# A change to a kernel

A Trainium2 kernel in raw Bass. Each change is traced through the code before it is run; then its result is given, and at the end why.

## The kernel

This version passes the check below. Parts that the changes do not touch are left out, as marked.

~~~python
from contextlib import ExitStack
import concourse.bass as bass
from concourse import mybir
F32 = mybir.dt.float32
F16 = mybir.dt.float16
I32 = mybir.dt.int32
U16 = mybir.dt.uint16
BF16 = mybir.dt.bfloat16
ALU = mybir.AluOpType
ACT = mybir.ActivationFunctionType
AX = mybir.AxisListType
P = 128
BK = 64
HALF = 16
H1, H2 = 13, 8
HG = 6
BB = 30
GS = 10
GROUPS = BB // GS
# ... lines 20 to 26 stand in the diff
    return bass.ds(start, size)
def wait(eng, sem, value):
    if isinstance(value, int) and value <= 0:
        return
    eng.wait_ge(sem, value)
def build(nc, a, out):
    N, D = a["x"].shape
    E = a["src"].shape[0]
    HID = a["L0_ffn_w1"].shape[1]
    T = -(-N // P)
    TAIL = N - (T - 1) * P
    NB = 2 * T
    KD = D // P
    KF = HID // P
    HEADS, HC = 8, 32
# ... lines 42 to 45 left out
    G = -(-E // (P * BB))
# ... lines 47 to 50 left out
    UNITS = GC // 2
    STEPS = PR * UNITS
    CAP = 2 * STEPS
# ... lines 54 to 63 stand in the diff
    NW = 26
    FOUR = 4
    NQ = -(-T // FOUR)
    MIX = NQ + 1
    SPILL = 2
# ... lines 69 to 75 stand in the diff
        sems = {}
        def S(name):
            if name not in sems:
                sems[name] = ctx.enter_context(nc.semaphore(name))
# ... lines 80 to 86 stand in the diff
            for m in shape[1:]:
                n *= m
            width = n if dt in (F32, I32) else -(-n // 2)
            assert at + width <= AW, (at, shape)
            flat = arena_a[0:shape[0], at:at + width]
            if dt != F32:
                flat = flat.bitcast(dt)
# ... lines 94 to 97 left out
        class Region:
            def __init__(self, at):
                self.at = at
            def take(self, shape, dt=F32):
                t = place_at(self.at, shape, dt)
                n = 1
                for m in shape[1:]:
                    n *= m
                self.at += n if dt in (F32, I32) else -(-n // 2)
                return t
        base = sb("base", [P, T * D])
        side = sb("side", [P, T * D])
        spare = T * D - GS * P
        r1 = Region(0)
        raw = r1.take([P, 4, SLOTS])
        bkt = r1.take([P, SLOTS], BF16)
        MIXED = r1.at
# ... lines 115 to 130 left out
        diag = r1.take([P, NB])
        rankf = r1.take([P, GROUPS * NB], F16)
        stage_rec = r1.take([P, 2, GC * 4])
# ... lines 134 to 139 stand in the diff
        wlow = r2.take([P, KD, D])
        whigh = r2.take([P, KD, D])
        att_rows = r2.take([P, 2, D])
# ... lines 143 to 149 stand in the diff
        keyf = r2.take([P, 4, T])
        cand = r2.take([P, 15])
        cnt = r2.take([P, 15])
        thr = r2.take([P, 2, 5])
        mask = r2.take([P, T])
        assert r2.at <= SORTED
# ... lines 156 to 162 stand in the diff
        lg_prod = r2.take([P, 2, D])
        fh = r2.take([P, KF, P])
        lead = {"base": 0, "side": 0}
        def lead_take(where, shape, dt=F32):
            n = 1
            for m in shape[1:]:
                n *= m
            width = n if dt in (F32, I32) else -(-n // 2)
            at = lead[where]
            lead[where] = at + width
            assert lead[where] <= spare
            flat = (base if where == "base" else side)[0:shape[0], at:at + width]
            if dt != F32:
                flat = flat.bitcast(dt)
            if len(shape) == 2:
                return flat
            names = "abcd"[:len(shape) - 1]
            return flat.rearrange(f"p ({' '.join(names)}) -> p {' '.join(names)}", **dict(zip(names, shape[1:])))
# ... lines 181 to 202 left out
        ddi = lead_take("base", [P, G], I32)
        dlo = lead_take("base", [P, G], I32)
# ... lines 205 to 211 stand in the diff
        bqkv = lead_take("side", [P, 3 * D])
        wkv = lead_take("side", [P, KD, 2 * D])
        wq = lead_take("side", [P, KD, D])
# ... lines 215 to 218 left out
        free = ht[:, :, :, :, :].rearrange("p a k u n -> p (a k u n)")
        rest = free[:, 0:2 * D]
        part = free[:, 2 * D:3 * D].bitcast(BF16)
# ... lines 222 to 228 left out
        atm = lead_take("base", [P, KD, D])
# ... lines 230 to 286 stand in the diff
        const_1_5 = sb("const_1_5", [P, 1])
# ... lines 288 to 293 left out
        bank = [ctx.enter_context(nc.psum_tensor(f"bank{i}", [P, 512], F32)) for i in range(8)]
# ... lines 295 to 311 left out
        def parity(a, par):
            return a % 2 if isinstance(a, int) else par
        def tiles_of(a):
# ... lines 315 to 343 stand in the diff
            return v.rearrange("(t p) d -> p t d", p=P)
# ... lines 345 to 348 left out
        def _(sp):
            sp.wait_ge(S("raw_padded"), 3)
            for k, name in ((0, "src"), (3, "dst"), (1, "edge_weight"), (2, "edge_weight_n2")):
# ... lines 352 to 354 left out
                with nc.allow_non_contiguous_dma(reason="the few edges beyond whole columns"):
                    sp.dma_start(dst[:, 0:FULL], v[0:FULL * P].rearrange("(p t) -> p t", p=P)).then_inc(sem, 16)
                    sp.dma_start(dst[0:REST, FULL:FULL + 1], v[FULL * P:E].rearrange("(p t) -> p t", t=1)).then_inc(sem, 16)
            sp.dma_start(wqkv[:, :, :], a["L0_mix_w_qkv"].rearrange("(k p) n -> p k n", p=P)).then_inc(S("qkv_loaded"), 16)
            sp.dma_start(bqkv[:, :], a["L0_mix_b_qkv"].rearrange("(o n) -> o n", o=1).to_broadcast([P, 3 * D])).then_inc(S("qkv_loaded"), 16)
            def load_x(a, par):
                wait(sp, S("xn_ready"), a - 1)
                sp.sem_inc(S("sp_tick"), 1)
# ... lines 363 to 367 left out
            def store_xn(a):
                sp.wait_ge(S("xn_ready"), a + 1)
                sp.sem_inc(S("sp_tick"), 1)
                if tiles_of(a) == 1:
                    sp.dma_start(tail_rows(xn_dram), xs[0:TAIL, 0, :]).then_inc(S("xn_stored"), 16)
                else:
                    sp.dma_start(quad_rows(xn_dram, a), xs[:, :, :]).then_inc(S("xn_stored"), 16)
            load_x(0, 0)
            sp.dma_start(b2m, a["L0_mix_b2"].rearrange("(o n) -> o n", o=1).to_broadcast([P, D])).then_inc(S("b2_loaded"), 16)
            sp.dma_start(b2f, a["L0_ffn_b2"].rearrange("(o n) -> o n", o=1).to_broadcast([P, D])).then_inc(S("b2_loaded"), 16)
            load_x(1, 1)
            cols = dict(reason="biases by partition")
            sp.dma_start(att_mlp[:, :], a["L0_gnn_att_vec_mlp"].rearrange("d o -> o d").to_broadcast([P, D])).then_inc(S("w_loaded"), 16)
            sp.dma_start(br[:, :], a["L0_ffn_br"].rearrange("(o n) -> o n", o=1).to_broadcast([P, 1])).then_inc(S("w_loaded"), 16)
# ... lines 382 to 403 left out
            def load_mix(a, par):
                wait(sp, S("l3_ready"), a - 1)
                sp.sem_inc(S("sp_tick"), 1)
                one = tiles_of(a) == 1
# ... lines 408 to 411 left out
                wait(sp, S("mix_sum"), a)
                sp.sem_inc(S("sp_tick"), 1)
                wait(sp, S("mxt_done"), 2 * a)
                sp.sem_inc(S("sp_tick"), 1)
                if one:
                    sp.dma_start(xs[0:TAIL, 0, :], tail_rows(xn_dram)).then_inc(S("mix_loaded"), 16)
                else:
                    sp.dma_start(xs[:, :, :], quad_rows(xn_dram, a)).then_inc(S("mix_loaded"), 16)
# ... lines 420 to 425 left out
            for k, name in enumerate(("L0_gnn_att_vec_low", "L0_gnn_att_vec_high")):
                sp.dma_start(att_rows[:, k, :], a[name].rearrange("d o -> o d").to_broadcast([P, D])).then_inc(S("rows_loaded"), 16)
# ... lines 428 to 457 stand in the diff
                sp.dma_start(out[t0 * P:full * P, :].rearrange("(t p) d -> p t d", p=P),
# ... lines 459 to 462 left out
        def _(pool):
            def const(ins):
                ins.then_inc(S("const"), 1)
            pool.memset(raw[:, 0, :].bitcast(I32)[:, FULL:SLOTS], NB * BK).then_inc(S("raw_padded"), 1)
            pool.memset(raw[:, 3, :].bitcast(I32)[:, FULL:SLOTS], 0).then_inc(S("raw_padded"), 1)
# ... lines 468 to 495 left out
            def piece(ins):
# ... lines 497 to 515 left out
            def scatter(g, par):
                pool.wait_ge(S("rec_staged"), g + 1)
                pool.sem_inc(S("pool_tick"), 1)
                pool.wait_ge(S("idx_ready"), g + 1)
                pool.sem_inc(S("pool_tick"), 1)
                for u in range(UNITS):
                    pool.indirect_dma_start(
                        rec_dram, bass.IndirectOffsetOnAxis(ap=idx[0:PR, par, u:u + 1], axis=0),
                        stage_rec[0:PR, par, u * 8:(u + 1) * 8], None).then_inc(S(f"scattered{par}"), 16)
# ... lines 525 to 546 stand in the diff
        @block.vector
        def _(dve):
            chain = [0]
            def step(ins, do_wait=True):
                chain[0] += 1
                ins.then_inc(S("dve_step"), 1)
                if do_wait:
                    dve.wait_ge(S("dve_step"), chain[0])
# ... lines 555 to 562 left out
            for half in range(2):
                c0, n = half * SLOTS // 2, SLOTS // 2 // HG
                for k, (o, w) in enumerate(((oh1, H1), (oh2, H2))):
                    ov = o.rearrange("p (g h j) -> p g h j", h=w, j=HG)[:, half * n:(half + 1) * n]
                    for v in range(w):
                        dve.tensor_scalar(ov[:, :, v, :], h12[:, k, c0:c0 + n * HG].rearrange("p (g j) -> p g j", j=HG), float(v), None,
                                          ALU.is_equal).then_inc(S("digits_ready"), 1)
# ... lines 570 to 578 left out
            step(dve.tensor_scalar(neg98[:, :], ident[:, NB:NB + 1], -1.0, None, ALU.mult), False)
            step(dve.tensor_copy(bkt[:, :], digit[:, 0, :]), False)
# ... lines 581 to 587 stand in the diff
            prod4 = prod[:, :, :].rearrange("p (s j) b -> p s j b", s=GROUPS)
            same4 = same[:, :, :].rearrange("p (s j) k -> p s j k", s=GROUPS)
# ... lines 590 to 596 left out
            def find_ties(g):
                b = bkt3[:, ds(g * GROUPS, GROUPS), :]
                dve.tensor_tensor(same4, b.unsqueeze(3).to_broadcast([P, GROUPS, GS, GS]),
                                  b.unsqueeze(2).to_broadcast([P, GROUPS, GS, GS]), ALU.is_equal).then_inc(S("same_set"), 1)
# ... lines 601 to 608 left out
            def place(g, par):
# ... lines 610 to 612 left out
                with nc.allow_low_precision(reason="whole numbers below 2 ** 13, one of a bucket's and at most nine ties"):
                    dve.tensor_tensor(prod[:, :, 0:H], prod[:, :, 0:H], prod[:, :, H:2 * H], ALU.add).then_inc(S("prod_half"), 1)
                    dve.wait_ge(S("prod_half"), g + 1)
                    dve.tensor_reduce(posi[:, :], prod[:, :, 0:H], AX.X, ALU.add).then_inc(S("pos_set"), 1)
                dve.wait_ge(S("pos_set"), g + 1)
                dve.tensor_scalar(gci[:, :], posi[:, :], GC - 1, None, ALU.bitwise_and).then_inc(S("cell_set"), 1)
# ... lines 619 to 621 left out
                if isinstance(g, int) and g == G - 1:
                    step(dve.tensor_tensor(p32[:, par, :], posi[:, :], gci[:, :], ALU.subtract))
                    dve.tensor_tensor(p32[:, par, :], p32[:, par, :], pad_off[:, :], ALU.add).then_inc(S("pos_ready"), 1)
# ... lines 625 to 698 left out
            def mix_out(a, par):
# ... lines 700 to 709 left out
                dve.tensor_tensor(xl[:, par, 0:m, :], side[:, ds(FOUR * a * D, m * D)].rearrange("p (t d) -> p t d", d=D),
                                  att_mlp[:, :].unsqueeze(1).to_broadcast([P, m, D]), ALU.mult).then_inc(S("l3_prod"), 1)
                dve.wait_ge(S("l3_prod"), a + 1)
                dve.tensor_reduce(l3[:, ds(FOUR * a, m)], xl[:, par, 0:m, :], AX.X, ALU.add).then_inc(S("l3_ready"), 1)
            def slot(g, par, kv, ln, post, mix, mixed):
                more = not isinstance(g, int) or g + 1 < G
                first = isinstance(g, int) and g == 0
# ... lines 717 to 732 left out
                if is_batch(g):
                    cells(g)
# ... lines 735 to 740 stand in the diff
                    ln_moments(ln, 1 - par)
# ... lines 742 to 795 left out
            def fold_w1():
                dve.wait_ge(S("w1p_done"), 1)
# ... lines 798 to 803 stand in the diff
                    wv = wqkv[:, k, :].rearrange("p (h s c) -> p h s c", h=HEADS, s=3)[:, :, 1:3, :]
                    mk = wmean[:, k * 16:(k + 1) * 16].rearrange("p (h s) -> p h s", s=2)
                    step(dve.tensor_reduce(mk, wv, AX.X, ALU.add))
# ... lines 807 to 812 left out
                dve.sem_inc(S("wkv_ready"), 1)
# ... lines 814 to 821 left out
            dve.tensor_reduce(hcnt[0:M, :, :].rearrange("p b k -> p (b k)"), hsel[0:M, :, :], AX.X, ALU.add).then_inc(S("hist_split"), 1)
# ... lines 823 to 831 left out
            dve.tensor_scalar(diag[0:NB, :], ident[0:NB, 0:NB], lpo[0:NB, 0:1], None, ALU.mult).then_inc(S("diag_ready"), 1)
# ... lines 833 to 836 left out
            dve.tensor_tensor_scan(incl[0:NR, :], runs_all[0:NR, :], ones_f[0:NR, 0:G], 0.0, ALU.add, ALU.mult).then_inc(S("totals_ready"), 1)
# ... lines 838 to 856 left out
            dve.sem_inc(S("bkv_ready"), 1)
# ... lines 858 to 860 left out
            dve.scalar_tensor_tensor(delta[0:NR, :], excl[0:NR, :], gstart[0:NR, 0:1], lposs[0:NR, :],
                                     ALU.add, ALU.subtract).then_inc(S("delta_ready"), 1)
            step(dve.tensor_copy(pclip[:, :], bank[6][0:1, 128:128 + NR]))
# ... lines 864 to 905 stand in the diff
                    ins.then_inc(S("pa"), 1)
                    dve.wait_ge(S("pa"), n0 + k)
                if isinstance(i, int) and i == 0:
# ... lines 909 to 919 left out
                dve.tensor_reduce(sg[:, 5, 0:1], sg[:, 3, :], AX.X, ALU.min).then_inc(S("att_in"), 1)
# ... lines 921 to 933 left out
                dve.sem_inc(S("dve_tick"), 1)
# ... lines 935 to 938 left out
                dve.tensor_scalar(nri[:, 1:2], nri[:, 0:1], -1.0, float(0x5F3759DF), ALU.mult, ALU.add).then_inc(S("x1_guess"), 1)
            def post_b(i):
                dve.wait_ge(S("x1_rs"), i + 1)
                wait(dve, S("xt_psum"), i)
                dve.tensor_scalar(x2n[:, :], x1[:, :], mv[:, 0:1], nr[:, 4:5], ALU.subtract, ALU.mult).then_inc(S("x2_ready"), 1)
# ... lines 944 to 948 left out
                dve.tensor_scalar(wall[:, ds(i, 1)], nr[:, 5:6], br[:, 0:1], None, ALU.add).then_inc(S("w_ready"), 1)
                dve.wait_ge(S("w_ready"), i + 1)
# ... lines 951 to 968 stand in the diff
            step(dve.tensor_copy(wkey[:, 0:T - 1], wall[:, 0:T - 1]))
            dve.wait_ge(S("w_masked"), 1)
            wb = wkey[:, :].bitcast(I32)
# ... lines 972 to 980 left out
            for part in range(2):
                key = keyf[:, 0 if part == 0 else 2, :]
                for r in range(4):
# ... lines 984 to 987 left out
                    dve.tensor_reduce(cnt[:, :], cmpb[:, :, :], AX.X, ALU.add).then_inc(S("cnt_ready"), 1)
# ... lines 989 to 1027 left out
        def _(act):
            def quotients(g, s, par):
# ... lines 1030 to 1036 left out
                flat = quot.rearrange("p j q -> p (j q)")
# ... lines 1038 to 1086 left out
            def slot(g, par, kv, ln, post, mix, mixed):
                more = not isinstance(g, int) or g + 1 < G
                pairs = pairs_of(kv) if kv is not None else pairs_of(mix) if mix is not None else ()
                done, ready = ("xt_done", "xt_ready") if kv is not None else ("mxt_done", "mxt_ready")
# ... lines 1091 to 1128 left out
            def gelu(i, part):
                act.wait_ge(S("f1_psum"), 2 * i + part + 1)
                for f in range(part * KF // 2, (part + 1) * KF // 2):
# ... lines 1132 to 1138 stand in the diff
                    ins = act.activation(aggt[:, k, :, :].rearrange("p v (h n) -> p v h n", h=2),
                                         bank[2][:, k * D:(k + 1) * D].rearrange("p (h v n) -> p v h n", h=2, v=2), ACT.Copy)
                ins.then_inc(S("aggt_ready"), 1)
                act.wait_ge(S("lh_psum"), i)
                wait(act, S("lh_used"), i - 1)
# ... lines 1144 to 1165 left out
            def scale_y(a):
                act.wait_ge(S("y_psum"), a + 1)
                act.wait_ge(S("w_ready"), a + 1)
                act.activation(side[:, ds(a * D, D)], bank[7][:, 0:D], ACT.Copy, scale=wall[:, ds(a, 1)]).then_inc(S("y_ready"), 1)
            def stage(i, here, before1, before2, before3):
                if before1:
                    sums(i)
# ... lines 1173 to 1179 stand in the diff
                if not here:
                    scale_y(i - 3)
                    gelu(i - 2, 0)
                    newton(i)
                    gelu(i - 2, 1)
                    return
                if before1:
                    newton(i)
                if before3:
                    scale_y(i - 3)
                if before2:
                    gelu(i - 2, 0)
                    gelu(i - 2, 1)
# ... lines 1193 to 1206 left out
        def _(pe):
            def mm(out_, lhsT, rhs, start, stop, **kw):
                return pe.matmul(out_, lhsT, rhs, start=start, stop=stop, **kw)
            def ranks(g):
                pe.wait_ge(S("oh_ready"), g + 1)
                wait(pe, S("idx_ready"), g - 1)
# ... lines 1213 to 1225 left out
            for g in range(G):
                if g % (G // 2) == 0:
                    pe.wait_ge(S("digits_ready"), (H1 + H2) * (1 + g // (G // 2)))
# ... lines 1229 to 1239 left out
            mm(bank[6][0:NR, 32:32 + G], before_f[0:NR, 0:NR], runs[0:NR, :], True, True).then_inc(S("lpos_ready"), 1)
            pe.wait_ge(S("diag_ready"), 1)
            ranks(0)
            pe.wait_ge(S("totals_ready"), 1)
            mm(bank[6][0:NR, 64:65], before_f[0:NR, 0:NR], incl[0:NR, G - 1:G], True, True)
# ... lines 1245 to 1250 stand in the diff
                sv = steps[:, :].rearrange("p (u q) -> p u q", u=UNITS)
                dg = dig[:, :, :].rearrange("p g c -> p (g c)")
# ... lines 1253 to 1255 left out
            def permute(g, s, par):
                pe.wait_ge(S("quot_ready"), GROUPS * g + s + 1)
                pe.wait_ge(S("cellrec_ready"), GROUPS * g + s + 1)
                if s == 0:
                    wait(pe, S("rec_staged"), g)
                moved = bank[1][:, par * P:(par + 1) * P]
                for j in range(GS):
                    ins = mm(moved, quots[s][:, j, :], cellrec[:, s * GS + j, :], s == 0 and j == 0, s == GROUPS - 1 and j == GS - 1,
                             skip_group_check=True)
# ... lines 1265 to 1269 left out
            def transposes(a, pr, n, done, ready):
                wait(pe, S(ready), 2 * a + pr)
# ... lines 1272 to 1274 left out
                ins.then_inc(S(done), 1)
            def kv_product(a, t):
                pr, u = t // 2, t % 2
                pe.wait_ge(S("xt_ready"), 2 * a + pr + 1)
                wait(pe, S("kn_ready"), FOUR * a - FOUR + t + 1)
                wait(pe, S("v_copied"), FOUR * a - FOUR + t + 1)
# ... lines 1281 to 1285 left out
            def add_kv(a, t, n=P):
                pe.wait_ge(S("kn_ready"), FOUR * a + t + 1)
                pe.wait_ge(S("v_copied"), FOUR * a + t + 1)
# ... lines 1289 to 1342 left out
            def slot(g, par, kv, ln, post, mix, mixed):
                more = not isinstance(g, int) or g + 1 < G
# ... lines 1345 to 1390 left out
                if more and not (isinstance(g, int) and g == 0):
                    ranks(g + 1)
# ... lines 1393 to 1409 stand in the diff
                        ins = mm(bank[4 + part][:, (f % 4) * P:(f % 4 + 1) * P], w1f[:, k, f * P:(f + 1) * P], x2t[:, k, :],
                                 k == 0, k == KD - 1)
                return ins
            def down(lo, hi):
                for f in range(lo, hi):
# ... lines 1415 to 1422 stand in the diff
                        for h in range(2):
                            ins = pe.transpose(bank[2][:, k * D + h * P:k * D + (h + 1) * P], agg[:, h, k * P:(k + 1) * P], ident[:, :])
                    ins.then_inc(S("at_psum"), 1)
                if before3:
                    wait(pe, S("y_ready"), i - 3)
                    mm(bank[7][:, 0:D], ones_b[0:65, :], b2f3[0:65, :], True, False)
                    pe.wait_ge(S("fh_ready"), (i - 2) * KF)
                if before2:
                    pe.wait_ge(S("x2_ready"), i - 1)
                    for k in range(KD):
                        ins = pe.transpose(bank[6][:, k * P:(k + 1) * P], x2n[:, k * P:(k + 1) * P], ident[:, :])
                    ins.then_inc(S("xt_psum"), 1)
                if before1:
                    if isinstance(i, int) and i == 1:
                        pe.wait_ge(S("ffn_loaded"), 16 * 4)
                    pe.wait_ge(S("aggt_ready"), i)
                    wait(pe, S("lh_ready"), i - 1)
                    for v, w in enumerate((wlow, whigh)):
                        for k in range(KD):
                            ins = mm(bank[3][:, v * D:(v + 1) * D], aggt[:, k, v, :], w[:, k, :], k == 0, k == KD - 1)
# ... lines 1443 to 1449 stand in the diff
                    pe.wait_ge(S("x2t_ready"), i - 1)
                    for part in range(2):
# ... lines 1452 to 1459 stand in the diff
            def down_bias(a):
                wait(pe, S("y_ready"), a)
# ... lines 1462 to 1487 left out
            mm(bank[0][:, 200:201], ones_f[:, :], kc[:, 1:2], True, True).then_inc(S("eq_done"), 1)
# ... lines 1489 to 1508 left out
~~~

## The check

Each version is built for the chip and then run in the instruction-level simulator with its race detector on. The run must end, and the outputs must be finite and agree with the reference within bounds. A version can fail by a data race, a semaphore race, a deadlock, NaN or inf, wrong values, a read of memory that it has not written, or a refusal by the build. The simulator fills memory that was never written with NaN and refuses most reads of bytes that still belong to an earlier tile.

## Change 1, to the kernel above

~~~diff
--- before.py
+++ after.py
@@ -20,7 +20,8 @@
 GC = 32
 OFF = 2016
 GR = 32
-RR = 64
+VIS = 5
+NBUF = 4
 EPS = 1e-5
 SENTINEL = -3.0e38
 def ds(start, size):
@@ -54,10 +55,11 @@
     CHUNKS = G * STEPS
     NT = NB + 1
     NR = H1 * H2
-    COLS = 2 * -(-(E + NB * G) // (2 * P))
-    CBITS = (COLS - 1).bit_length()
-    SEL = 12
+    COLS = 4 * -(-(E + NB * G) // (4 * P))
+    CBITS = COLS.bit_length()
+    BOTH = 2 * VIS
     NG = -(-COLS // HALF)
+    QUADS = COLS // 4
     SCAT = 16 * UNITS
     KEEP = max(1, int(0.5 * N)) - 1
     Q = T // 2
@@ -69,7 +71,7 @@
     OUT = ((0, 4), (4, 10), (10, 18), (18, 26), (26, 34), (34, 42), (42, 49))
     assert D == 256 and HID == 1024 and T == 49 and NB < NT <= NR and G % 2 == 0 and G == 28
     assert BB * P + NB <= PR * GC and T == FOUR * (NQ - 1) + 1 and G == 2 * MIX and BB * P + NB - OFF <= 2048 and OFF % GC == 0 and BB % HG == 0 and FULL < SLOTS
-    assert CHUNKS * 2 < 2 ** 17 and 3 * CBITS < 31 and GR > 4 and NG * HALF * P // 2 <= CHUNKS and (COLS - GR) % 2 == 0 and (NB * BK) // (BK * H2) < H1
+    assert CHUNKS * 2 < 2 ** 17 and 2 * CBITS <= 24 and GR == 32 and BOTH == 10 and 8 * P >= COLS and NG * HALF >= COLS + BOTH and NG * HALF * P // 2 <= CHUNKS and COLS % 4 == 0 and (NB * BK) // (BK * H2) < H1
     xn_dram = nc.dram_tensor("xn_rows", (N, D), F32).ap()
     rec_dram = nc.dram_tensor("sorted_records", (CHUNKS, 8), F32).ap()
     with ExitStack() as ctx:
@@ -80,7 +82,7 @@
             return sems[name]
         def sb(name, shape, dt=F32):
             return ctx.enter_context(nc.sbuf_tensor(name, shape, dt))
-        AW = 24300
+        AW = 26000
         arena_a = sb("arena", [P, AW])
         def place_at(at, shape, dt=F32):
             n = 1
@@ -134,6 +136,33 @@
         quots = [base[:, spare:T * D].rearrange("p (j q) -> p j q", q=P), side[:, spare:T * D].rearrange("p (j q) -> p j q", q=P),
                  r1.take([P, GS, P])]
         iota_q = r1.take([P, STEPS], U16)
+        iota32 = r1.take([P, P])
+        earlier = r1.take([P, GS, GS], BF16)
+        before_f = r1.take([P, P])
+        qiota = r1.take([P, UNITS], I32)
+        lpo = r1.take([P, G])
+        lq = r1.take([P, G])
+        dig = r1.take([P, G, 2], BF16)
+        same = r1.take([P, BB, GS], BF16)
+        posi = r1.take([P, BB], I32)
+        gci = r1.take([P, BB], I32)
+        p32 = r1.take([P, 2, BB])
+        dtmp = r1.take([P, UNITS])
+        idx = r1.take([P, 2, UNITS], I32)
+        wmean = r1.take([P, 2 * KD * HEADS])
+        bmean = r1.take([P, 2 * HEADS])
+        att_mlp = r1.take([P, D])
+        st4 = r1.take([P, FOUR, 6])
+        mv4 = r1.take([P, FOUR, 2])
+        sd4 = r1.take([P, 2, FOUR])
+        kvs = r1.take([P, 3, FOUR, 2 * HEADS])
+        rvs = r1.take([P, FOUR, 2 * HEADS])
+        rkv = r1.take([P, FOUR, HEADS])
+        off = r1.take([P, GC])
+        pad_off = r1.take([P, BB])
+        r2 = Region(0)
+        rring = r2.take([P, NG * HALF, 4])
+        assert r2.at <= MIXED
         r2 = Region(MIXED)
         w1f = r2.take([P, KD, HID])
         w2f = r2.take([P, KF, D])
@@ -143,7 +172,6 @@
         wr = r2.take([P, D])
         x1 = r2.take([P, D])
         x2n = r2.take([P, D])
-        rring = r2.take([P, RR, 4])
         x2t = r2.take([P, KD, P])
         wkey = r2.take([P, T])
         keyi = r2.take([P, 4, T], I32)
@@ -156,7 +184,10 @@
         r2 = Region(SORTED)
         cmpb = place_at(SORTED, [P, 15, T])
         gring = r2.take([P, GR, D])
-        msel = r2.take([P, SEL, P])
+        msel = r2.take([P, NBUF, VIS, P])
+        here = r2.take([P, NBUF, VIS, BK], BF16)
+        msel_x = r2.take([P, P])
+        here_x = r2.take([P, BK])
         agg = r2.take([P, 2, D])
         aggt = r2.take([P, KD, 2, P])
         lh = r2.take([P, 2 * D])
@@ -205,7 +236,15 @@
         pclip = lead_take("side", [1, NR])
         pint = lead_take("side", [1, NR], I32)
         ptab = lead_take("side", [1, NR], I32)
-        pparts = lead_take("side", [1, 3, T], I32)
+        pcol = r1.take([1, NB + 1])
+        starts = r1.take([1, 2, NB])
+        span = r1.take([1, NB])
+        over = r1.take([1, NB])
+        over_sum = r1.take([1, NB])
+        words = r1.take([1, NB])
+        far = r1.take([P, 2, NB])
+        past = r1.take([P, 2, NB])
+        last = r1.take([P, 6])
         halfdiff = lead_take("side", [P, P])
         off_i = lead_take("side", [P, GC], I32)
         wqkv = lead_take("side", [P, KD, 3 * D])
@@ -230,57 +269,33 @@
         ident = sb("ident", [P, P])
         ones_f = sb("ones_f", [P, P])
         ones_b = sb("ones_b", [P, P], BF16)
-        earlier = sb("earlier", [P, GS, GS], BF16)
         before = sb("before", [P, P], BF16)
-        before_f = sb("before_f", [P, P])
         zero_b = sb("zero_b", [P, KVW], BF16)
         iota_b = sb("iota_b", [P, NR], BF16)
         iota15 = sb("iota15", [P, 15])
         ramp = sb("ramp", [P, NR], I32)
-        iota32 = sb("iota32", [P, P])
-        qiota = sb("qiota", [P, UNITS], I32)
-        nbase = sb("nbase", [P, NB])
         io64 = sb("io64", [P, BK])
-        lpo = sb("lpo", [P, G])
-        lq = sb("lq", [P, G])
-        dig = sb("dig", [P, G, 2], BF16)
-        same = sb("same", [P, BB, GS], BF16)
-        posi = sb("posi", [P, BB], I32)
-        gci = sb("gci", [P, BB], I32)
-        p32 = sb("p32", [P, 2, BB])
-        dtmp = sb("dtmp", [P, UNITS])
-        idx = sb("idx", [P, 2, UNITS], I32)
-        packed = sb("packed", [1, T], I32)
-        wmean = sb("wmean", [P, 2 * KD * HEADS])
-        bmean = sb("bmean", [P, 2 * HEADS])
+        packed = sb("packed", [1, NB], I32)
+        more_at = sb("more_at", [1, NB], I32)
+        free_word = sb("free_word", [P, 1], I32)
         bq = sb("bq", [P, KD])
         gam_v = sb("gam_v", [P, HC])
         bet_v = sb("bet_v", [P, HC])
         gam_k = sb("gam_k", [P, 1])
         bet_k = sb("bet_k", [P, 1])
         b1m = sb("b1m", [P, KD])
-        att_mlp = sb("att_mlp", [P, D])
         att9 = sb("att9", [P, 9])
         br = sb("br", [P, 1])
         b1f = sb("b1f", [P, KF])
         b2f3 = sb("b2f3", [P, D], BF16)
         st6 = sb("st6", [P, 6])
         mv = sb("mv", [P, 2])
-        st4 = sb("st4", [P, FOUR, 6])
-        mv4 = sb("mv4", [P, FOUR, 2])
-        sd4 = sb("sd4", [P, 2, FOUR])
         kv_sum = sb("kv_sum", [P, 2 * KD])
         kv_row = sb("kv_row", [P, 2 * KD])
-        kvs = sb("kvs", [P, 3, FOUR, 2 * HEADS])
-        rvs = sb("rvs", [P, FOUR, 2 * HEADS])
-        rkv = sb("rkv", [P, FOUR, HEADS])
-        off = sb("off", [P, GC])
-        pad_off = sb("pad_off", [P, BB])
         bp = sb("bp", [P, KD])
         b1p = sb("b1p", [P, KD])
         lg = sb("lg", [P, 3])
         l3 = sb("l3", [P, T])
-        here_nodes = sb("here_nodes", [P, 2, BK])
         sg = sb("sg", [P, 8, 3])
         nr = sb("nr", [P, 8])
         nri = sb("nri", [P, 2], I32)
@@ -315,29 +330,17 @@
             return 1 if isinstance(a, int) and a == NQ - 1 else FOUR
         def pairs_of(a):
             return ((0, 1),) if tiles_of(a) == 1 else ((0, 2), (1, 2))
-        def col_ranges(eng, i):
-            v = eng.value_load(packed[0:1, ds(i, 1)], min_val=0, max_val=2 ** (3 * CBITS) - 1)
-            one = 2 ** CBITS
-            return [eng.snap(e, min_val=0, max_val=COLS - 1) for e in (v % one, (v // one) % one, v // (one * one))]
-        def bucket_cols(eng, lo, hi, side, body):
-            body(lo, 1, 8 + 2 * side, True)
-            more = eng.snap(hi - lo, min_val=0, max_val=COLS - 1)
-            fours = eng.snap(more // 4, min_val=0, max_val=COLS // 4)
-            with eng.If(fours > 0):
-                with eng.Fori(0, fours) as t:
-                    body(lo + 4 * t + 1, 2, 4 * side, False)
-                    body(lo + 4 * t + 3, 2, 4 * side + 2, False)
-            with eng.If(more % 4 > 1):
-                body(lo + (more & (2 ** CBITS - 4)) + 1, 2, 4 * side, False)
-            with eng.If(more % 2 > 0):
-                body(hi, 1, 9 + 2 * side, False)
+        def bucket_word(eng, b):
+            return eng.value_load(packed[0:1, b:b + 1], min_val=0, max_val=2 ** (2 * CBITS) - 1)
+        def first_col(eng, word):
+            return eng.snap(word % 2 ** CBITS, min_val=0, max_val=COLS - 1)
+        def extra_cols(eng, word):
+            return eng.snap((word // 2 ** CBITS) % 2 ** CBITS, min_val=0, max_val=COLS - 1)
+        def extras_so_far(eng, b):
+            return eng.value_load(more_at[0:1, b:b + 1], min_val=0, max_val=COLS - 1)
         def pipeline(eng, stage, end):
-            stage(0, True, False, False, False)
-            stage(1, True, True, False, False)
-            stage(2, True, True, True, False)
-            with eng.Fori(3, T) as i:
-                stage(i, True, True, True, True)
-            stage(T, False, True, True, True)
+            for i in range(T + 1):
+                stage(i, i < T, i > 0, i > 1, i > 2)
             end()
         def quad_rows(dram, a):
             v = dram[ds(a * FOUR * P, FOUR * P), :] if not isinstance(a, int) else dram[a * FOUR * P:(a + 1) * FOUR * P, :]
@@ -428,30 +431,37 @@
             sp.dma_start(wr[:, :], a["L0_ffn_wr"].rearrange("d o -> o d").to_broadcast([P, D])).then_inc(S("rows_loaded"), 16)
             for par in range(2):
                 sp.wait_ge(S(f"scattered{par}"), SCAT * (G // 2))
-            def load_records(group, ring):
+            def load_records(piece):
                 flat = rec_dram.rearrange("c (h f) -> (c h) f", f=4)
-                src = flat[ds(group * (P * HALF), P * HALF), :] if not isinstance(group, int) else flat[group * P * HALF:(group + 1) * P * HALF, :]
+                src = flat[piece * P * HALF:(piece + 1) * P * HALF, :]
                 with nc.allow_non_contiguous_dma(reason="one record to a partition"):
-                    sp.dma_start(rring[:, ring * HALF:(ring + 1) * HALF, :], src.rearrange("(t p) f -> p t f", p=P)).then_inc(S(f"records{ring}"), 16)
-            for r in range(4):
-                load_records(r, r)
-            def relay(kk, u, columns=GR):
-                k = 2 * kk + u
-                for j in range(columns // 2):
-                    sp.wait_ge(S(f"gathered{j}"), 32 * k + 32)
-                    sp.sem_inc(S("g_ready"), 2)
-                    if j == GR // 4 - 1 and not (isinstance(k, int) and k == 0):
-                        sp.wait_ge(S("col_free"), GR * k + 4)
-                        for v in range(2):
-                            if not (isinstance(k, int) and 2 * k + 2 + v >= NG):
-                                load_records(2 * k + 2 + v, 2 * (1 - u) + v)
-            relay(0, 0)
-            relay(0, 1)
-            with sp.Fori(1, COLS // RR) as kk:
-                relay(kk, 0)
-                relay(kk, 1)
-            for u in range(-(-(COLS % RR) // GR)):
-                relay(COLS // RR, u, min(GR, COLS % RR - u * GR))
+                    sp.dma_start(rring[:, piece * HALF:(piece + 1) * HALF, :],
+                                 src.rearrange("(t p) f -> p t f", p=P)).then_inc(S(f"records{piece % 4}"), 16)
+            def records_in(piece):
+                sp.wait_ge(S(f"records{piece % 4}"), 16 * (piece // 4) + 16)
+                sp.sem_inc(S("rec_ready"), HALF)
+            sp.wait_ge(S("frees_known"), 1)
+            for piece in range(4):
+                load_records(piece)
+            records_in(0)
+            for q in range(QUADS):
+                sp.wait_ge(S(f"gathered{q % (GR // 4)}"), 64 * (q // (GR // 4)) + 64)
+                sp.sem_inc(S("g_ready"), 4 if q + 1 < QUADS else 4 + BOTH)
+                if q % 2 == 1 and 4 * q + 12 < COLS:
+                    group = (q + 1) // 2 + 1
+                    if group >= GR // 8:
+                        word = sp.value_load(free_word[group:group + 1, 0:1], min_val=1, max_val=2 ** 19 - 1)
+                        used = sp.snap(word % 256, min_val=1, max_val=255)
+                        used_x = sp.snap(word // 256, min_val=1, max_val=2 ** 11 - 1)
+                        sp.wait_ge(S("sel_used"), used)
+                        sp.sem_inc(S("sp_tick"), 1)
+                        sp.wait_ge(S("sel_x_used"), used_x)
+                        sp.sem_inc(S("col_free"), 8)
+                if q % 4 == 0:
+                    if q // 4 + 1 < NG:
+                        records_in(q // 4 + 1)
+                    if q // 4 + 4 < NG:
+                        load_records(q // 4 + 4)
             for n, (t0, t1) in enumerate(OUT):
                 sp.wait_ge(S("out_ready"), n + 1)
                 full = min(t1, T - 1)
@@ -525,22 +535,16 @@
             for g in range(G):
                 scatter(g, g % 2)
             pool.wait_ge(S("xn_stored"), 16 * NQ)
-            def gather(kk, columns=RR):
-                for v in range(columns):
-                    if v % HALF == 0:
-                        pool.wait_ge(S(f"records{v // HALF}"), 16 * kk + 16)
-                        pool.sem_inc(S("pool_tick"), 1)
-                    free = RR * kk + v + 1 - GR + 4
-                    if v % 2 == 0 and not (isinstance(free, int) and free <= 0):
-                        pool.wait_ge(S("col_free"), free)
-                        pool.sem_inc(S("pool_tick"), 1)
-                    pool.indirect_dma_start(
-                        gring[:, v % GR, :], None, xn_dram,
-                        bass.IndirectOffsetOnAxis(ap=rring[:, v, 3:4].bitcast(I32), axis=0)).then_inc(S(f"gathered{v % GR // 2}"), 16)
-            gather(0)
-            with pool.Fori(1, COLS // RR) as kk:
-                gather(kk)
-            gather(COLS // RR, COLS % RR)
+            for c in range(COLS):
+                if c % HALF == 0:
+                    pool.wait_ge(S(f"records{c // HALF % 4}"), 16 * (c // HALF // 4) + 16)
+                    pool.sem_inc(S("pool_tick"), 1)
+                if c % 8 == 0 and c >= GR:
+                    pool.wait_ge(S("col_free"), c + 8 - GR)
+                    pool.sem_inc(S("pool_tick"), 1)
+                pool.indirect_dma_start(
+                    gring[:, c % GR, :], None, xn_dram,
+                    bass.IndirectOffsetOnAxis(ap=rring[:, c, 3:4].bitcast(I32), axis=0)).then_inc(S(f"gathered{c % GR // 4}"), 16)
             pool.wait_ge(S("w_ready"), T)
             pool.affine_select(out=wkey[:, T - 1:T], in_=wall[:, T - 1:T], compare_op=ALU.is_ge, fill=SENTINEL,
                                base=TAIL - 1, pattern=[[0, 1]], channel_multiplier=-1).then_inc(S("w_masked"), 1)
@@ -581,7 +585,6 @@
             step(dve.tensor_copy(iota32[:, :], row32[:, :]), False)
             step(dve.tensor_tensor(earlier[:, :, :], iota_b[:, 0:GS].unsqueeze(2).to_broadcast([P, GS, GS]),
                                    iota_b[:, 0:GS].unsqueeze(1).to_broadcast([P, GS, GS]), ALU.is_gt), False)
-            step(dve.tensor_scalar(nbase[:, :], ramp[:, 0:NB], float(BK), None, ALU.mult), False)
             step(dve.tensor_copy(io64[:, :], ramp[:, 0:BK]), False)
             step(dve.tensor_copy(off[:, :], off_i[:, :]))
             bkt3 = bkt[:, :].rearrange("p (u j) -> p u j", j=GS)
@@ -735,6 +738,8 @@
                     cell_records(g)
                 if first:
                     wkv_weights()
+                if isinstance(g, int) and g == 1:
+                    free_words()
                 if fold:
                     fold_q()
                 if ln is not None:
@@ -798,6 +803,23 @@
                 step(dve.tensor_copy(w1p[:, :, :].rearrange("p j c -> p (j c)"), bank[6][:, :]), False)
                 step(dve.tensor_tensor(b1p[:, :], bank[3][:, 8:8 + KD], b1m[:, :], ALU.add))
                 dve.memset(nr[:, 0:1], 0.0).then_inc(S("w1p_ready"), 1)
+            def free_words():
+                step(dve.tensor_copy(last[:, 0:1], qiota[:, 0:1]))
+                step(dve.tensor_scalar(last[:, 0:1], last[:, 0:1], 8.0 / UNITS, float(7 - GR), ALU.mult, ALU.add))
+                step(dve.tensor_scalar(past[:, :, :], far[:, :, :], last[:, 0:1], None, ALU.is_le), False)
+                step(dve.tensor_tensor(far[:, 1, :], far[:, 1, :], far[:, 0, :], ALU.subtract), False)
+                step(dve.tensor_scalar(last[:, 1:2], last[:, 0:1], float(1 - VIS), None, ALU.add))
+                step(dve.tensor_reduce(last[:, 2:4], past[:, :, :], AX.X, ALU.add), False)
+                step(dve.tensor_scalar(far[:, 0, :], far[:, 0, :], -1.0, last[:, 1:2], ALU.mult, ALU.add), False)
+                step(dve.tensor_scalar(far[:, 1, :], far[:, 1, :], float(-VIS), None, ALU.add))
+                step(dve.scalar_tensor_tensor(far[:, 0, :], far[:, 0, :], 0.0, far[:, 1, :], ALU.max, ALU.min))
+                step(dve.tensor_reduce(last[:, 4:5], far[:, 0, :], AX.X, ALU.add), False)
+                step(dve.tensor_tensor(last[:, 5:6], last[:, 3:4], last[:, 2:3], ALU.is_ge))
+                step(dve.scalar_tensor_tensor(last[:, 5:6], last[:, 2:3], 2.0, last[:, 5:6], ALU.mult, ALU.add), False)
+                step(dve.tensor_scalar(last[:, 4:5], last[:, 4:5], 256.0, 255.0, ALU.mult, ALU.add))
+                step(dve.tensor_tensor(last[:, 4:5], last[:, 4:5], last[:, 5:6], ALU.add))
+                step(dve.tensor_copy(free_word[:, :], last[:, 4:5]))
+                dve.sem_inc(S("frees_known"), 1)
             def wkv_weights():
                 dve.wait_ge(S("qkv_loaded"), 32)
                 for k in range(KD):
@@ -864,42 +886,61 @@
             step(dve.memset(pclip[:, NB:NR], float(COLS * P - 1)))
             step(dve.tensor_copy(pint[:, :], pclip[:, :]))
             step(dve.tensor_scalar(ptab[:, :], pint[:, :], 7, None, ALU.logical_shift_right))
-            for k in range(3):
-                part = ptab[:, k:k + 2 * T].rearrange("p (t u) -> p t u", u=2)[:, :, 0]
-                step(dve.tensor_scalar(pparts[:, k, :], part, CBITS * k, None, ALU.logical_shift_left))
-            step(dve.tensor_tensor(packed[:, :], pparts[:, 0, :], pparts[:, 1, :], ALU.bitwise_or))
-            dve.tensor_tensor(packed[:, :], packed[:, :], pparts[:, 2, :], ALU.bitwise_or).then_inc(S("ptab_ready"), 1)
+            step(dve.tensor_copy(pcol[:, :], ptab[:, 0:NB + 1]))
+            step(dve.tensor_tensor(span[:, :], pcol[:, 1:NB + 1], pcol[:, 0:NB], ALU.subtract))
+            step(dve.tensor_scalar(over[:, :], span[:, :], float(1 - BOTH), 0.0, ALU.add, ALU.max))
+            step(dve.tensor_tensor_scan(over_sum[:, :], over[:, :], ones_f[0:1, 0:NB], 0.0, ALU.add, ALU.mult), False)
+            step(dve.scalar_tensor_tensor(words[:, :], over[:, :], float(2 ** CBITS), pcol[:, 0:NB], ALU.mult, ALU.add), False)
+            step(dve.tensor_copy(starts[:, 0, :], pcol[:, 0:NB]), False)
+            step(dve.scalar_tensor_tensor(starts[:, 1, :], pcol[:, 0:NB], float(VIS), over[:, :], ALU.add, ALU.add))
+            step(dve.tensor_tensor(over_sum[:, :], over_sum[:, :], over[:, :], ALU.subtract))
+            step(dve.tensor_copy(more_at[:, :], over_sum[:, :]), False)
+            dve.tensor_copy(packed[:, :], words[:, :]).then_inc(S("ptab_ready"), 1)
             dve.wait_ge(S("diff_ready"), 1)
             step(dve.tensor_copy(ddi[0:NR, :], bank[7][0:NR, 0:G]))
             step(dve.tensor_scalar(dlo[0:NR, :], ddi[0:NR, :], 255, None, ALU.bitwise_and))
             step(dve.tensor_tensor(dig[0:NR, :, 0], ddi[0:NR, :], dlo[0:NR, :], ALU.subtract), False)
             step(dve.tensor_copy(dig[0:NR, :, 1], dlo[0:NR, :]))
+            dve.wait_ge(S("starts_spread"), 1)
+            step(dve.tensor_copy(far[:, :, :], bank[7][:, P:P + 2 * NB].rearrange("p (s b) -> p s b", s=2)))
             dve.wait_ge(S("const"), 18)
             schedule(dve, slot)
             dve.wait_ge(S("ptab_ready"), 1)
-            def select(b, col, n, at_slot, first):
-                it = dve.snap(col + b)
-                gathered = dve.snap(col + n)
-                at = dve.snap((col % RR) * 4)
-                flat = rring[:, :, :].rearrange("p s f -> p (s f)")
-                free = dve.snap(it + 2 if first else it + 1)
-                dve.wait_ge(S("g_ready"), gathered)
-                dve.wait_ge(S("sel_used"), free)
-                for j in range(n):
-                    a_j = at if j == 0 else dve.snap(((col + j) % RR) * 4)
-                    dve.scalar_tensor_tensor(msel[:, at_slot + j, :].rearrange("p (v n) -> p v n", v=2), here_nodes[:, :, :],
-                                             flat[:, ds(a_j, 1)],
-                                             flat[:, ds(a_j + 1, 2)].unsqueeze(2).to_broadcast([P, 2, BK]),
-                                             ALU.is_equal, ALU.mult).then_inc(S("sel_ready"), 1)
-                if not first:
-                    dve.sem_inc(S("col_free"), n)
-            def bucket(b, lo, hi, side_of):
-                if not (isinstance(b, int) and b == 0):
-                    dve.wait_ge(S("sel_ready"), lo + b + 1)
-                dve.tensor_scalar(here_nodes[:, :, :], io64[:, :].unsqueeze(1).to_broadcast([P, 2, BK]), nbase[:, ds(b, 1)], None,
-                                  ALU.add).then_inc(S("nodes_set"), 1)
-                dve.wait_ge(S("nodes_set"), b + 1)
-                bucket_cols(dve, lo, hi, side_of, lambda col, n, slot, first: select(b, col, n, slot, first))
+            fields = arena_a[:, :]
+            def hot(out_, b, at, n):
+                r = fields[:, ds(at, 4 * n)].rearrange("p (c f) -> p c f", f=4)
+                return dve.scalar_tensor_tensor(out_, io64[:, :].unsqueeze(1).to_broadcast([P, n, BK]), float(BK * b),
+                                                r[:, :, 0:1].to_broadcast([P, n, BK]), ALU.add, ALU.is_equal)
+            def weigh(out_, hots, at, n):
+                r = fields[:, ds(at, 4 * n)].rearrange("p (c f) -> p c f", f=4)
+                return dve.tensor_tensor(out_, hots.unsqueeze(2).to_broadcast([P, n, 2, BK]),
+                                         r[:, :, 1:3].unsqueeze(3).to_broadcast([P, n, 2, BK]), ALU.mult)
+            def select(b, visit, at):
+                buf = visit % NBUF
+                hot(here[:, buf, :, :], b, at, VIS).then_inc(S("here_set"), 1)
+                dve.wait_ge(S("here_set"), visit + 1)
+                weigh(msel[:, buf, :, :].rearrange("p c (v n) -> p c v n", v=2), here[:, buf, :, :], at, VIS).then_inc(S("sel_ready"), 1)
+            def extras(b, lo, more):
+                with dve.If(more > 0):
+                    done = extras_so_far(dve, b)
+                    with dve.Fori(0, more) as e:
+                        at = dve.snap((lo + e + VIS) * 4, min_val=0, max_val=(COLS - 1) * 4)
+                        dve.wait_ge(S("rec_ready"), dve.snap(lo + e + VIS + 1))
+                        dve.wait_ge(S("sel_x_used"), dve.snap(done + e + 1))
+                        hot(here_x[:, :].unsqueeze(1), b, at, 1).then_inc(S("here_x_set"), 1)
+                        dve.wait_ge(S("here_x_set"), dve.snap(done + e + 1))
+                        weigh(msel_x[:, :].rearrange("p (c v n) -> p c v n", c=1, v=2), here_x[:, :].unsqueeze(1), at, 1).then_inc(S("sel_x_ready"), 1)
+            def bucket(b):
+                word = bucket_word(dve, b)
+                lo = first_col(dve, word)
+                more = extra_cols(dve, word)
+                dve.wait_ge(S("rec_ready"), dve.snap(lo + VIS))
+                wait(dve, S("sel_used"), 2 * b + 1 - NBUF)
+                select(b, 2 * b, dve.snap(lo * 4, min_val=0, max_val=(COLS - 1) * 4))
+                extras(b, lo, more)
+                dve.wait_ge(S("rec_ready"), dve.snap(lo + more + BOTH))
+                wait(dve, S("sel_used"), 2 * b + 2 - NBUF)
+                select(b, 2 * b + 1, dve.snap((lo + more + VIS) * 4, min_val=0, max_val=(COLS - 1 + VIS) * 4))
             def post_a(i):
                 n0 = 13 * i
                 def nxt(ins, k):
@@ -951,18 +992,16 @@
             def stage(i, here, before1, before2, before3):
                 if here:
                     dve.sem_inc(S("dve_tick"), 1)
-                    lo, mid, hi = col_ranges(dve, i)
                 if before2:
                     post_b(i - 2)
                 if here:
-                    bucket(2 * i, lo, mid, 0)
+                    bucket(2 * i)
                 if before1:
                     post_a(i - 1)
                 if here:
-                    bucket(2 * i + 1, mid, hi, 1)
+                    bucket(2 * i + 1)
             step(dve.tensor_scalar(att_neg[:, :, :], att9[:, :].rearrange("p (a b) -> p b a", a=3), -1.0 / 12.0, None, ALU.mult))
             step(dve.memset(const_1_5[:, :], 1.5))
-            dve.sem_inc(S("sel_ready"), 1)
             def end():
                 post_b(T - 1)
             pipeline(dve, stage, end)
@@ -1132,7 +1171,7 @@
                     act.activation(fh[:, f, :], bank[4 + part][:, (f % 4) * P:(f % 4 + 1) * P], ACT.Gelu_apprx_tanh,
                                    bias=b1f[:, f:f + 1]).then_inc(S("fh_ready"), 1)
             def sums(i):
-                act.wait_ge(S("acc_b"), i)
+                act.wait_ge(S("sel_used"), 4 * i)
                 act.activation(agg[:, 1, :], bank[1][:, 0:D], ACT.Copy).then_inc(S("agg_b"), 1)
                 act.wait_ge(S("at_psum"), i)
                 for k in range(KD):
@@ -1173,7 +1212,7 @@
                 if before2:
                     copy_x2t(i - 2)
                 if here:
-                    act.wait_ge(S("acc_a"), i + 1)
+                    act.wait_ge(S("sel_used"), 4 * i + 2)
                     act.activation(agg[:, 0, :], bank[0][:, 0:D], ACT.Copy).then_inc(S("agg_a"), 1)
                 if before1:
                     attention(i)
@@ -1245,6 +1284,8 @@
             mm(bank[6][0:1, 128:128 + NR], incl[0:NR, G - 1:G], before_f[0:NR, 0:NR], True, True).then_inc(S("gstart_ready"), 1)
             pe.wait_ge(S("delta_ready"), 1)
             mm(bank[7][0:NR, 0:G], halfdiff[0:NR, 0:NR], delta[0:NR, :], True, True).then_inc(S("diff_ready"), 1)
+            pe.wait_ge(S("ptab_ready"), 1)
+            mm(bank[7][:, P:P + 2 * NB], ones_f[0:1, :], starts[0:1, :, :].rearrange("o s b -> o (s b)"), True, True).then_inc(S("starts_spread"), 1)
             def chunk_dests(g):
                 pe.wait_ge(S("steps_set"), g + 1)
                 pe.wait_ge(S("rank_copied"), G if isinstance(g, int) and g == G - 1 else g + 2)
@@ -1393,17 +1434,31 @@
             schedule(pe, slot)
             pe.wait_ge(S("ptab_ready"), 1)
             pe.wait_ge(S("rec_staged"), G)
-            def sum_cols(b, col, n, at_slot, first, acc):
-                ready = pe.snap(col + b + 1)
-                gathered = [pe.snap(((col + j) % GR) * D) for j in range(n)]
-                rows = gring[:, :, :].rearrange("p s d -> p (s d)")
-                for j in range(n):
-                    pe.wait_ge(S("sel_ready"), ready + j + 1)
-                    mm(acc[:, 0:D], msel[:, at_slot + j, :], rows[:, ds(gathered[j], D)], first and j == 0, False,
-                       skip_group_check=True).then_inc(S("sel_used"), 1)
-            def bucket(b, lo, hi, side_of, acc, done):
-                bucket_cols(pe, lo, hi, side_of, lambda col, n, slot, first: sum_cols(b, col, n, slot, first, acc))
-                mm(acc[:, 0:1], zero_b[:, 0:P], zero_b[:, 0:1], False, True, skip_group_check=True).then_inc(S(done), 1)
+            rows = gring[:, :, :].rearrange("p s d -> p (s d)")
+            def add_col(acc, weights, col, start, stop):
+                at = pe.snap((col % GR) * D)
+                return mm(acc[:, 0:D], weights, rows[:, ds(at, D)], start, stop, skip_group_check=True)
+            def bucket(b, acc):
+                word = bucket_word(pe, b)
+                lo = first_col(pe, word)
+                more = extra_cols(pe, word)
+                pe.wait_ge(S("g_ready"), pe.snap(lo + VIS))
+                pe.wait_ge(S("sel_ready"), 2 * b + 1)
+                for j in range(VIS):
+                    ins = add_col(acc, msel[:, 2 * b % NBUF, j, :], lo + j, j == 0, False)
+                ins.then_inc(S("sel_used"), 1)
+                with pe.If(more > 0):
+                    done = extras_so_far(pe, b)
+                    with pe.Fori(0, more) as e:
+                        pe.wait_ge(S("g_ready"), pe.snap(lo + e + VIS + 1))
+                        pe.wait_ge(S("sel_x_ready"), pe.snap(done + e + 1))
+                        add_col(acc, msel_x[:, :], lo + e + VIS, False, False).then_inc(S("sel_x_used"), 1)
+                rest = pe.snap(lo + more)
+                pe.wait_ge(S("g_ready"), pe.snap(rest + BOTH))
+                pe.wait_ge(S("sel_ready"), 2 * b + 2)
+                for j in range(VIS):
+                    ins = add_col(acc, msel[:, (2 * b + 1) % NBUF, j, :], rest + VIS + j, False, j == VIS - 1)
+                ins.then_inc(S("sel_used"), 1)
             def up(part):
                 for f in range(part * KF // 2, (part + 1) * KF // 2):
                     for k in range(KD):
@@ -1415,8 +1470,6 @@
                     ins = mm(bank[7][:, 0:D], fh[:, f, :], w2f[:, f, :], False, f == KF - 1)
                 return ins
             def stage(i, here, before1, before2, before3):
-                if here:
-                    lo, mid, hi = col_ranges(pe, i)
                 if before1:
                     pe.wait_ge(S("agg_b"), i)
                     for k in range(KD):
@@ -1443,7 +1496,7 @@
                     ins.then_inc(S("lh_psum"), 1)
                 if here:
                     wait(pe, S("agg_a"), i)
-                    bucket(2 * i, lo, mid, 0, bank[0], "acc_a")
+                    bucket(2 * i, bank[0])
                 if before3:
                     down(0, KF).then_inc(S("y_psum"), 1)
                 if before2:
@@ -1452,8 +1505,8 @@
                         up(part).then_inc(S("f1_psum"), 1)
                 if here:
                     wait(pe, S("agg_b"), i)
-                    bucket(2 * i + 1, mid, hi, 1, bank[1], "acc_b")
-            pe.sem_inc(S("sel_used"), 3)
+                    bucket(2 * i + 1, bank[1])
+            pe.sem_inc(S("sel_x_used"), 1)
             def count_total(r):
                 pe.wait_ge(S("cnt_ready"), r + 1)
                 mm(bank[0][:, 0:15], ones_f[:, :], cnt[:, :], True, True).then_inc(S("cnt_total"), 1)
~~~

### Trace

1. The diff in order.
- Constants: RR and SEL go; VIS=5, NBUF=4, BOTH=10, QUADS=COLS//4 arrive. COLS becomes a multiple of 4.
- AW rises from 24300 to 26000. Many small tiles move from `sb` into r1. `rring` moves to arena offset 0 with all NG*HALF columns. `msel` becomes [P,4,5,P]; `here`, `msel_x` and `here_x` are new.
- New r1 tiles: pcol, starts, span, over, over_sum, words, far, past, last. New `sb` tiles: more_at and free_word; packed grows to NB.
- `pipeline` is unrolled in Python.
- SP: `frees_known`, `rec_ready`, `g_ready` by quads, and `col_free` from `free_word`.
- Pool: an unrolled gather on eight `gathered` semaphores.
- DVE: `free_words`, the packed table, a read of `bank[7][:, P:P+2*NB]`, and two five-column visits plus an extras loop.
- ACT: waits on `sel_used` instead of acc_a and acc_b.
- PE: a new matmul into bank 7 after `diff_ready`, then the visit and extras loops.

2. Sizes. G=28 with BB*P=3840 puts E between 103681 and 107520. COLS is then roughly 830 to 862 and CBITS is 10, so 2*CBITS=20 and words stay exact in fp32. For COLS=836, NG=53 and 848 >= 846 satisfies the new assertion. E itself is not printed, so the exact residue cannot be formed. `rring` takes 3392 words for NG=53. Raw plus bkt take 3360+420=3780 words, so `r2.at <= MIXED` holds.

3. Does loading `rring` overwrite live raw or bkt data? SP first waits `scattered0` and `scattered1` for all 28 batches, and a scatter needs that batch's staged records and indices. Both raw and bkt are consumed before those exist. Closed. Whether the relocated r1 tiles meet gring depends on left-out lines, so nothing is concluded there.

4. Bucket table. `over = max(span - 9, 0)` and a bucket covers span+1 columns, so ten columns plus `over` cover it. For span=8: visits lo..lo+4 and lo+5..lo+9, no extras. For span=12: over=3, extras lo+5..lo+7, second visit lo+8..lo+12. Correct. The scan minus `over` is an exclusive sum, matching `extras_so_far`.

5. Last bucket. With lo=COLS-1 the second visit ends at COLS+8. SP's last increment is 4+BOTH, so g_ready reaches COLS+10 while the wait is for at most COLS+9. Its gring slots hold earlier gathered columns. rec_ready reaches NG*16 >= COLS+10. No hang here.

6. free_words. If qiota holds 16 per partition in its first column, last=8g-25, exactly the last column that group g overwrites. Group 4 gives 7. The packed word is 256*(extras+1) + 2*c0 + ge - 1, where ge says whether c1 >= c0. With c0=1, c1=1 SP waits sel_used >= 2; with c1=0 it waits >= 1. The extra 1 matches PE's `sem_inc(S("sel_x_used"), 1)`. The in-place steps wait before dependent reads: last[:,2:4] is covered by the wait after far[:,1], and last[:,4] by the wait after the `is_ge`.

7. Can SP starve PE? At q=5 SP has released 24 columns and asks for visits starting at or before column 7. The first needs at most 12 columns, and an earlier required second visit at most 17. In general last=4q-13, so about 4q-2 columns suffice against 4q+4 released. Closed.

8. Semaphore reuse. Quad 0 waits gathered0 >= 64. Quad 8 increments that semaphore only after group 4 is released at q=5, so rounds cannot mix. For records, piece 4 is loaded at q=0 after quad 0 has arrived, hence after Pool passed its wait on records0. Closed.

9. Select buffers. DVE visit v waits sel_used >= v-3 before reusing buffer v%4. PE increments sel_used on the fifth matmul of each visit, and the Trainium skill's TensorE page states that matmuls complete in program order. ACT's 4*i+2 equals both visits of bucket 2i having finished, and 4*i equals the previous odd bucket's. These counts agree.

10. Bank 7 in the setup. PE executes:
`mm(bank[7][0:NR, 0:G], ...).then_inc(S("diff_ready"), 1)`
`pe.wait_ge(S("ptab_ready"), 1)`
`mm(bank[7][:, P:P + 2 * NB], ...).then_inc(S("starts_spread"), 1)`.
DVE executes:
`dve.tensor_copy(packed...).then_inc(S("ptab_ready"), 1)`
`dve.wait_ge(S("diff_ready"), 1)`
`step(dve.tensor_copy(ddi[0:NR, :], bank[7][0:NR, 0:G]))`.
Is the ddi read ordered before the second matmul? The increment PE waits for sits on the packed copy, before DVE's ddi read. The completion of that read raises only dve_step, on which no printed PE line waits here. `starts_spread` orders the matmul only before the later `far` copy.

11. Do these accesses share a bank conflict domain? The read covers columns 0..27, partitions 0..103; the write covers columns 128..323, all 128 partitions. The bytes are disjoint, but both lie in bank 7 and meet in all four quadrants. The Trainium skill's PSUM page says such a TensorE write and VectorE read at once collide even on disjoint columns, and that guarding must be by bank and quadrant.

12. Timing. After delta_ready PE has one small matmul, while DVE has the whole pclip, pint, ptab and packed chain. PE therefore normally sits at ptab_ready. When packed completes, DVE's diff_ready wait is already satisfied and it starts reading bank 7, while PE is released to write bank 7. The overlap is the natural schedule. Before the change this starts matmul did not exist.

13. Weighing. The table arithmetic, gather ring, select ring and final columns close on the printed lines. The bank 7 pair lacks an ordering edge and occurs in setup, before any bucket visit. Hidden arena aliasing is a secondary uncertainty. The forecast is a data race in the form of a PSUM bank conflict between PE's starts matmul and DVE's ddi copy.

Verdict before the run: it fails with a data race (chance of passing: 24 in 100).

### Result

The version failed with a data race.

~~~text
PsumBankConflict: PSUM bank conflict (core 0): PE WRITE(bank7) and the earlier DVE READ(bank7) both use PSUM bank 7, partitions 0-31, and nothing orders them: the earlier instruction is DVE instruction #130 and engine PE is only synchronized with DVE instructions through #129.
Prior Instruction I-7236 : DVE TensorCopy wait:S[diff_ready]>=1 out=[dt.int32@base_set+9549:[[12544, 104], [1, 28]]] in=[dt.float32@bank7_set:[[512, 104], [1, 28]]]  update:S[dve_step]++1
Current Instruction I-25927 :  PE Matmult wait:S[ptab_ready]>=1 out=[dt.float32@bank7_set+128:[[512, 128], [1, 196]]] in=[dt.float32@arena_set+24088:[[26000, 1], [1, 196]], dt.float32@ones_f_set:[[128, 1], [1, 128]]] start_tensor_calc=True stop_tensor_calc=True tile_size=(32, 128) tile_position=(0, 0)  update:S[starts_spread]++1
~~~

## Trying a fix

Steps 10 to 12 found this fault. The DVE read is instruction #130, the `ddi` copy, while PE is synchronized only through #129, the `packed` copy that raises `ptab_ready`. Raising it after the waited `ddi` step supplies the missing order without another semaphore.

~~~diff
--- before.py
+++ after.py
@@ -896,7 +896,7 @@
             step(dve.tensor_tensor(over_sum[:, :], over_sum[:, :], over[:, :], ALU.subtract))
             step(dve.tensor_copy(more_at[:, :], over_sum[:, :]), False)
-            dve.tensor_copy(packed[:, :], words[:, :]).then_inc(S("ptab_ready"), 1)
             dve.wait_ge(S("diff_ready"), 1)
             step(dve.tensor_copy(ddi[0:NR, :], bank[7][0:NR, 0:G]))
+            dve.tensor_copy(packed[:, :], words[:, :]).then_inc(S("ptab_ready"), 1)
             step(dve.tensor_scalar(dlo[0:NR, :], ddi[0:NR, :], 255, None, ALU.bitwise_and))
             step(dve.tensor_tensor(dig[0:NR, :, 0], ddi[0:NR, :], dlo[0:NR, :], ALU.subtract), False)
~~~

The `packed` copy now follows the wait on the `ddi` step, so `ptab_ready` orders the starts matmul after that bank 7 read. PE raises `diff_ready` before it waits on `ptab_ready`, so no cycle arises, and no count or tile changes. What remains is a fault hidden so far: arena overlap between relocated r1 tiles and later r2 tiles, or the dynamic loops after setup. Those rest partly on left-out lines and limit confidence. Chance of passing: 70 in 100.

The patched version failed with a data race.

~~~text
RaceCondition: Single-core race (core 0)
WRITE(arena) without proper synchronization with prior op READ(arena) which is DVE instruction #192, but this WRITE is only synchronized with DVE instructions through #191.
Prior Instruction I-7340 : DVE TensorScalarPtr wait:S[dve_step]>=71 out=[dt.float32@arena_set+24872:[[26000, 128], [1, 196]]] in=[dt.float32@arena_set+24676:[[26000, 128], [1, 196]], dt.float32@arena_set+25068:[[26000, 128], [1, 1]]] op0=AluOpType.is_le reverse0=False op1=AluOpType.bypass reverse1=False apply_transpose=False is_tensor_scalar_addr=False is_scalar_tensor_tensor=False is_tensor_tensor_scan=False negate_second_output=False  update:S[dve_step]++1
[cut]
~~~

### A second try, on top of the first

The bank 7 message is gone; a second fault, hidden until now, shows in `free_words`. DVE #192 is the `is_le` step: it reads 196 words of `far` at 24676 and `last[:, 0:1]` at 25068, and writes `past` at 24872. Its `False` skips the wait, so DVE is synchronized only through #191. The message is cut before the writing instruction; the next printed write into `far` is the in-place subtract on `far[:, 1, :]`, bytes that #192 still reads. Change 1 added both steps. The repair must wait for #192 before that write, so its `False` goes. The later unwaited steps are followed by a waited one before anything overwrites their inputs or reads their results.

~~~diff
--- before.py
+++ after.py
@@ -807,5 +807,5 @@
                 step(dve.tensor_copy(last[:, 0:1], qiota[:, 0:1]))
                 step(dve.tensor_scalar(last[:, 0:1], last[:, 0:1], 8.0 / UNITS, float(7 - GR), ALU.mult, ALU.add))
-                step(dve.tensor_scalar(past[:, :, :], far[:, :, :], last[:, 0:1], None, ALU.is_le), False)
+                step(dve.tensor_scalar(past[:, :, :], far[:, :, :], last[:, 0:1], None, ALU.is_le))
                 step(dve.tensor_tensor(far[:, 1, :], far[:, 1, :], far[:, 0, :], ALU.subtract), False)
                 step(dve.tensor_scalar(last[:, 1:2], last[:, 0:1], float(1 - VIS), None, ALU.add))
~~~

The wait on `dve_step` now covers the comparison before `far[:, 1, :]` is overwritten, and its value follows the chain already counted, so no count shifts and no cycle can form. The remaining steps of `free_words` and the select buffers recount cleanly. The run has yet to show the bucket phase, where relocated arena tiles meet later r2 tiles on left-out lines and the dynamic loops begin; that risk keeps the forecast moderate. Chance of passing: 64 in 100.

The patched version passed the check.

The run confirms both hunks together, in the simulator; the patched version was not run on a chip. They cure the two faults: `ptab_ready` now follows the `ddi` read, and `far[:, 1, :]` is rewritten only after the comparison. The second hunk was not tested alone. Given up are the earlier `packed` copy, which now also waits for `diff_ready`, and one unwaited pair of DVE steps; the change itself stays.

## Why change 1 failed

Two rules decide the case. The first is the message's, and the Trainium skill's PSUM page agrees: accesses by TensorE and VectorE to one bank and quadrant need ordering, even on disjoint columns. In the first kernel the printed lines have no PE matmul into bank 7 released by `ptab_ready` at this point.

The second is the race detector's: a DVE write over bytes that an earlier DVE step reads needs a wait or an explicit drain that covers that step, program order alone not counting. Before the change there was no `free_words`.

On a chip the first fault could do harm: the page reports `PSUM_COLLISION`, status 1004 and mostly wrong data for colliding readers. Whether the two overlap there was not run. `ptab_ready` releases only the matmul, while the read waits for `diff_ready` and follows the `packed` copy in DVE's queue, so an overlap is possible but not shown. For the second fault no chip run was made, and the simulator's message does not show that a chip would go wrong.

The trace in hindsight. Steps 10 and 11 decided the first fault, and the first run bears them out.

Step 6 passed over the second: "The in-place steps wait before dependent reads" looks at reads of fresh results and leaves out the in-place write to `far[:, 1, :]`, which overwrote what the unwaited comparison reads.

Step 2's "roughly 830 to 862" leaves out the rounding up to a multiple of 4: E from 103681 to 107520 gives COLS from 832 to 864. Its raw and bkt sizes rest on SLOTS, which is set in a left-out line, and step 6 assumes what `qiota` holds. Step 12's timing was an estimate; the message shows only the missing order. The patched version passes, which settles for the simulator, on the checked inputs, the doubts about arena overlap, starvation and the rings.

To carry over. When a change adds a matmul into a PSUM bank that another engine also reads or writes, check that waits order the two accesses, the later one released only at or after the earlier one's completion, by bank and quadrant and not by column. Where steps skip their waits, check overwrites of their inputs as well as reads of their results.
